# PSUM of the main path moved from two rotating tags to eight named banks handed out in code order, with the score phase and attention schedule regrouped around them

A Trainium2 kernel in Tile, reviewed for correctness before it was run.

## The reference

~~~python
import numpy as np
import jax
import jax.numpy as jnp
def _softmax(x, axis=-1):
    return jax.nn.softmax(x, axis=axis)
def _gelu(x):
    return jax.nn.gelu(x, approximate=True)
def _silu(x):
    return jax.nn.silu(x)
def _sigmoid(x):
    return jax.nn.sigmoid(x)
def _layernorm(x, axis=-1, eps=1e-5):
    m = jnp.mean(x, axis=axis, keepdims=True)
    v = jnp.var(x, axis=axis, keepdims=True)
    return (x - m) / jnp.sqrt(v + eps)
def _scatter_add(tgt, idx, src, axis=0):
    return tgt.at[idx].add(src)
def _segment_sum(src, seg, n):
    return jax.ops.segment_sum(src, seg, n)
kernel_name = 'mk_adj_preln_d1_adj_768_0c56ca'
def setup_inputs(seed: int = 0):
    np.random.seed(seed)
    _w = jnp.asarray
    def _rec_inputs():
        import jax
        import jax.numpy as jnp
        _gk = jax.random.key(seed)
        x = -0.0001538 + 1 * jax.random.normal(jax.random.fold_in(_gk, 1), (128, 128, 768), jnp.float32)
        _a = jax.random.bernoulli(jax.random.fold_in(_gk, 2), 0.125, (128, 128, 128))
        _af = _a.astype(jnp.float32)
        _af = _af * jax.random.uniform(jax.random.fold_in(_gk, 3), (128, 128, 128), jnp.float32, 0.05, 0.999992)
        adj = _af
        return x, adj
    x, adj = _rec_inputs()
    def _L0_gnn_setup():
        import jax, jax.numpy as jnp
        import numpy as np
        B, N, D, H = (8, 1024, 768, 12)
        HD = D // H
        def _split_heads(x):
            b, n, _ = x.shape
            return x.reshape(b, n, H, HD).transpose(0, 2, 1, 3)
        key = jax.random.key(seed)
        ks = jax.random.split(key, 10)
        input_graph = jax.random.normal(ks[0], (B, N, D), dtype=jnp.float32)
        u = jax.random.uniform(ks[1], (B, N, N), dtype=jnp.float32)
        keep = jax.random.uniform(ks[2], (B, N, N)) < 0.15
        adj = jnp.where(keep, u, 0.0)
        s = 1.0 / np.sqrt(D)
        Wq = jax.random.normal(ks[3], (D, D), dtype=jnp.float32) * s
        bq = jnp.zeros((D,), dtype=jnp.float32)
        Wk = jax.random.normal(ks[4], (D, D), dtype=jnp.float32) * s
        bk = jnp.zeros((D,), dtype=jnp.float32)
        Wv = jax.random.normal(ks[5], (D, D), dtype=jnp.float32) * s
        bv = jnp.zeros((D,), dtype=jnp.float32)
        beta = jnp.asarray(0.1, dtype=jnp.float32)
        return {'input_graph': input_graph, 'adj': adj, 'Wq': Wq, 'bq': bq, 'Wk': Wk, 'bk': bk, 'Wv': Wv, 'bv': bv, 'beta': beta}
    _L0_gnn_all = _L0_gnn_setup()
    _L0_gnn_in = {k: v for k, v in _L0_gnn_all.items() if k in ('Wq', 'bq', 'Wk', 'bk', 'Wv', 'bv', 'beta', )}
    del _L0_gnn_all
    return {
        "x": x,
        "adj": adj,
        "L0_gnn_Wq": _L0_gnn_in["Wq"],
        "L0_gnn_bq": _L0_gnn_in["bq"],
        "L0_gnn_Wk": _L0_gnn_in["Wk"],
        "L0_gnn_bk": _L0_gnn_in["bk"],
        "L0_gnn_Wv": _L0_gnn_in["Wv"],
        "L0_gnn_bv": _L0_gnn_in["bv"],
        "L0_gnn_beta": _L0_gnn_in["beta"],
    }
def reference(x, adj, L0_gnn_Wq, L0_gnn_bq, L0_gnn_Wk, L0_gnn_bk, L0_gnn_Wv, L0_gnn_bv, L0_gnn_beta):
    import jax
    import jax.numpy as jnp
    def _L0_gnn_ref(input_graph, adj, Wq, bq, Wk, bk, Wv, bv, beta):
        import jax, jax.numpy as jnp
        import numpy as np
        B, N, D, H = (8, 1024, 768, 12)
        HD = D // H
        def _split_heads(x):
            b, n, _ = x.shape
            return x.reshape(b, n, H, HD).transpose(0, 2, 1, 3)
        q = _split_heads(input_graph @ Wq + bq)
        k = _split_heads(input_graph @ Wk + bk)
        v = _split_heads(input_graph @ Wv + bv)
        scores = jnp.einsum('bhqd,bhkd->bhqk', q, k) / jnp.sqrt(jnp.asarray(HD, input_graph.dtype))
        adj_e = adj[:, None, :, :]
        scores = scores + beta * adj_e
        scores = jnp.where(adj_e > 0, scores, jnp.asarray(-9000000000000000.0, scores.dtype))
        probs = jax.nn.softmax(scores, axis=-1)
        out = jnp.einsum('bhqk,bhkd->bhqd', probs, v)
        return out.transpose(0, 2, 1, 3).reshape(input_graph.shape[0], input_graph.shape[1], D)
    h = jnp.maximum(_layernorm(x, axis=-1), 0.0)
    x = x + _L0_gnn_ref(h, adj, L0_gnn_Wq, L0_gnn_bq, L0_gnn_Wk, L0_gnn_bk, L0_gnn_Wv, L0_gnn_bv, L0_gnn_beta)
    return x
~~~

## The kernel before

This version passed the check below.

~~~python
import math
from contextlib import ExitStack
import concourse.bass as bass
import concourse.tile as tile
from concourse import mybir
from concourse.masks import make_identity
from concourse._compat import with_exitstack
F32 = mybir.dt.float32
I32 = mybir.dt.int32
U8 = mybir.dt.uint8
AF = mybir.ActivationFunctionType
ALU = mybir.AluOpType
AX = mybir.AxisListType
P = 128
HEADS = 12
GRP = 4
EPS = 1e-5
MASKED = -9000000000000000.0
SCORE_CAP = 60.0
BIAS_CAP = 20.0
SUM_CAP = 1e15
TINY = 1e-30
@with_exitstack
def kernel_body(
    ctx: ExitStack,
    tc: tile.TileContext,
    x: bass.AP,
    adj: bass.AP,
    wq: bass.AP,
    bq: bass.AP,
    wk: bass.AP,
    bk: bass.AP,
    wv: bass.AP,
    bv: bass.AP,
    beta: bass.AP,
    out: bass.AP,
):
    nc = tc.nc
    keep = ctx.enter_context(tc.tile_pool(name="keep", bufs=1))
    bad = keep.tile([1, 1], I32, name="bad")
    args = (x, adj, wq, bq, wk, bk, wv, bv, beta, out)
    direct(tc, *args, bad)
    again = nc.values_load(bad[0:1, 0:1])
    with tc.If(again > 0):
        general(tc, *args)
PRODUCTS = (
    ("S9", "T9", "c", (((1, 1), -1),)),
    ("A10", "T12", "a", (((1, 0), -1),)),
    ("S10", "T10", "b", (((1, 0), 1),)),
    ("S2", "T2", "c", (((0, 1), -1),)),
    ("S8", "B12", "d", (((1, 1), -1), ((1, 2), 1))),
    ("S6", "T6", "a", (((0, 0), -1),)),
    ("S3", "B01", "c", (((0, 2), -1),)),
    ("S7", "T7", "b", (((0, 0), 1),)),
    ("A12", "T4", "d", (((1, 0), -1),)),
    ("S14", "B21", "c", (((0, 1), 1),)),
    ("S0", "T0", "a", (((0, 2), 1),)),
    ("A01", "T13", "b", (((0, 1), 1),)),
    ("A02", "T1", "c", (((0, 0), 1),)),
    ("S5", "B22", "a", (((1, 2), 1),)),
    ("S11", "T11", "b", (((1, 1), 1),)),
)
SUMS_A = (
    ("S9", "A01", "A10", 1), ("S10", "A11", "A12", 1), ("S2", "A10", "A00", -1), ("S8", "A10", "A11", 1),
    ("S6", "S2", "A02", 1), ("S3", "A00", "A01", 1), ("S7", "A01", "S10", -1), ("S14", "S7", "A02", 1),
    ("S0", "A00", "A02", -1), ("S5", "A12", "S6", -1), ("S11", "A11", "A01", -1),
)
SUMS_B = (
    ("T9", "-B01", "B12", -1), ("T2", "B01", "B02", 1), ("T2", "T2", "B22", 1), ("T10", "B10", "B12", 1),
    ("T0", "B00", "B02", 1), ("T12", "-B00", "B12", -1), ("T6", "T0", "B22", 1), ("T7", "T10", "B21", -1),
    ("T1", "T6", "B20", 1), ("T1", "T1", "B21", -1), ("T4", "T10", "B20", -1), ("T11", "B11", "B12", 1),
    ("T11", "T11", "B21", -1), ("T13", "B11", "B01", -1), ("T13", "T13", "T10", -1),
)
HOME = {"B00": "T12", "B10": "T10", "B02": "T0", "B20": "T4", "B11": "T13"}
SLICES = ("qk0", "v", "qk1")
LAST = (0, 1, 2, 3, 5, 7, 6, 10, 11, 9, 4, 12, 8, 13, 14)
HT_AT = {"A01": 0, "A00": 1, "A11": 2, "A02": 3, "A10": 4, "A12": 9}
SUMS_AT = (5, 9, 6, 6, 7, 8, 9, 10, 11, 13, 14)
@with_exitstack
def direct(ctx, tc, x, adj, wq, bq, wk, bk, wv, bv, beta, out, bad):
    nc = tc.nc
    B, N, D = x.shape
    HD = D // HEADS
    NC = D // P
    NG = B // GRP
    W = GRP * N
    H2 = W // 2
    VH = D // 2
    VE = HD + 1
    ISCALE = math.sqrt(HD)
    SQ = 32
    NB = P // SQ
    QD = D // NB
    assert N == P and 2 * HD == P and B % GRP == 0 and W == 512 and NC == 6 and GRP == 4
    const = ctx.enter_context(tc.tile_pool(name="const", bufs=1))
    work = ctx.enter_context(tc.tile_pool(name="work", bufs=4))
    stat = ctx.enter_context(tc.tile_pool(name="stat", bufs=4))
    psum = ctx.enter_context(tc.tile_pool(name="psum", bufs=4, space=bass.MemoryType.PSUM))
    xg, A, biasT, vt, qk = {}, {}, {}, {}, {}
    def load_x(G, g, engines):
        t = xg[G, g] = work.tile([P, NB, QD], F32, tag="x", name=f"x_{G}_{g}")
        src = x[G * GRP + g].rearrange("(b i) (a f) -> a i b f", i=SQ, a=NB)
        for a in range(NB):
            engines[a % len(engines)].dma_start(t[a * SQ:(a + 1) * SQ], src[a])
    for g in range(GRP):
        load_x(0, g, (nc.sync, nc.scalar))
    ident = const.tile([P, P], F32, name="ident")
    make_identity(nc, ident)
    fold = const.tile([P, SQ], F32, name="fold")
    nc.vector.tensor_reduce(fold, ident.rearrange("p (a i) -> p i a", i=SQ), AX.X, ALU.add)
    mean8 = const.tile([P, NB, SQ], F32, name="mean8")
    made = nc.vector.tensor_scalar(mean8, fold[:, None, :].to_broadcast([P, NB, SQ]), -0.125, None, op0=ALU.mult)
    nhalf = const.tile([P, 1], F32, name="nhalf")
    nc.gpsimd.memset(nhalf, -0.5)
    ones = const.tile([P, 1], F32, name="ones")
    nc.gpsimd.memset(ones, 1.0)
    seen = const.tile([P, 2, 2 * GRP], F32, name="seen")
    nc.gpsimd.memset(seen, 0.0)
    seen_b = const.tile([P, GRP], F32, name="seen_b")
    nc.gpsimd.memset(seen_b, 0.0)
    vring = [const.tile([P, 2 * GRP, VE], F32, name=f"v{i}") for i in range(7)]
    for v in vring:
        nc.gpsimd.memset(v[:, :, HD:VE], 1.0)
    nv = [0]
    wt = {}
    def load_block(sl, k, j, t):
        def part(w, at, n):
            return w.rearrange("(p c) n -> p c n", c=NC)[:, 2 * k:2 * k + 2, at:at + n]
        if sl == "v":
            nc.sync.dma_start(t, part(wv, j * 2 * P, 2 * P))
        else:
            oc = j + 3 * int(sl[2])
            for i, w in enumerate((wq, wk)):
                nc.sync.dma_start(t[:, :, i * P:(i + 1) * P], part(w, oc * P, P))
    def load_weights(sl):
        for b in [f"B{k}{j}" for j in range(3) for k in range(3)]:
            t = const.tile([P, 2, H2], F32, name=f"{sl}_{HOME.get(b, b)}")
            load_block(sl, int(b[1]), int(b[2]), t)
            wt[sl, b] = t
    def sum_weights(sl, n):
        name, a, b, sign = SUMS_B[n]
        if (sl, name) not in wt:
            raw = [r for r, home in HOME.items() if home == name]
            wt[sl, name] = wt[sl, raw[0]] if raw else const.tile([P, 2, H2], F32, name=f"{sl}_{name}")
        if a[0] == "-":
            nc.vector.scalar_tensor_tensor(wt[sl, name], wt[sl, a[1:]], -1.0, wt[sl, b], op0=ALU.mult,
                                           op1=ALU.add if sign > 0 else ALU.subtract)
        else:
            nc.vector.tensor_tensor(wt[sl, name], wt[sl, a], wt[sl, b], ALU.add if sign > 0 else ALU.subtract)
    load_weights("qk0")
    beta_c = const.tile([P, 1], F32, name="beta_c")
    nc.scalar.dma_start(beta_c, beta[None, :].to_broadcast([P, 1]))
    nc.gpsimd.tensor_scalar(beta_c, beta_c, ISCALE, None, op0=ALU.mult)
    bqk = const.tile([P, 2, NC], F32, name="bqk")
    with nc.allow_non_contiguous_dma(reason="two biases of one row each"):
        nc.scalar.dma_start(bqk[:, 0, :], bq.rearrange("(c p) -> p c", p=P))
        nc.scalar.dma_start(bqk[:, 1, :], bk.rearrange("(c p) -> p c", p=P))
    bv_b = const.tile([P, D], F32, name="bv_b")
    st, pm, rstd, shift = {}, {}, {}, {}
    def stats(G, g):
        if G not in st:
            st[G] = stat.tile([P, GRP * NB, nc.vector.BN_STATS_DIM], F32, tag="st", name=f"st_{G}", bufs=2)
        for b in range(NB):
            nc.vector.bn_stats(st[G][:, g * NB + b, :], xg[G, g][:, b, :])
    def halves(G, lo, hi, n):
        return st[G].rearrange("p b (h m) -> p b h m", h=2)[:, lo:hi, :, n]
    def moments_1(G, lo, hi):
        n = hi - lo
        pm[G, lo] = psum.tile([P, 2, n, 2], F32, tag="at", name=f"pm_{G}_{lo}")
        for q in range(0, P, HD):
            nc.tensor.matmul(pm[G, lo][q:q + HD, 0], mean8.rearrange("p a i -> p (a i)")[:, q:q + HD],
                             halves(G, lo, hi, 1), start=True, stop=True)
        mean = stat.tile([P, n], F32, tag="mean", name=f"mean_{G}_{lo}", bufs=2)
        nc.vector.tensor_reduce(mean, pm[G, lo][:, 0], AX.X, ALU.add)
        d = stat.tile([P, n, 2], F32, tag="dev", name=f"dev_{G}_{lo}", bufs=2)
        nc.vector.tensor_tensor(d, halves(G, lo, hi, 1), mean[:, :, None].to_broadcast([P, n, 2]), ALU.add)
        nc.vector.tensor_tensor(d, d, d, ALU.mult)
        nc.vector.scalar_tensor_tensor(d, halves(G, lo, hi, 2), 2.0 / QD, d, op0=ALU.mult, op1=ALU.add)
        return mean, d
    squares = {}
    def moments_2(G, lo, hi, mean, d):
        n = hi - lo
        for q in range(0, P, HD):
            squares[0] = nc.tensor.matmul(pm[G, lo][q:q + HD, 1], mean8.rearrange("p a i -> p (a i)")[:, q:q + HD],
                                          d, start=True, stop=True)
        ve = stat.tile([P, n], F32, tag="ve", name=f"ve_{G}_{lo}", bufs=2)
        nc.vector.tensor_reduce(ve, pm[G, lo][:, 1], AX.X, ALU.add)
        nc.vector.tensor_scalar(ve, ve, -1.0, EPS, op0=ALU.mult, op1=ALU.add)
        r = stat.tile([P, n], F32, tag="rstd", name=f"rstd_{G}_{lo}", bufs=2)
        nc.gpsimd.tensor_tensor(r, ve, nhalf.to_broadcast([P, n]), ALU.pow)
        t = stat.tile([P, n], F32, tag="shift", name=f"shift_{G}_{lo}", bufs=2)
        shifted = nc.gpsimd.tensor_tensor(t, mean, r, ALU.mult)
        for b in range(lo, hi):
            rstd[G, b], shift[G, b] = r[:, b - lo:b - lo + 1], t[:, b - lo:b - lo + 1]
        return shifted
    def norm(G, g):
        for b in range(NB):
            t = xg[G, g][:, b, :]
            n = g * NB + b
            nc.scalar.activation(t, t, AF.Relu, bias=shift[G, n], scale=rstd[G, n])
    def to_hT(G, r, k):
        name = f"A{r}{k}"
        t = A[G, name] = work.tile([P, 2, H2], F32, tag=name, name=f"{name}_{G}", bufs=1 + (name in ("A01", "A02")))
        for g in range(2):
            src = xg[G, 2 * r + g].rearrange("p b (j c) -> p c b j", c=NC)[:, 2 * k:2 * k + 2]
            last = nc.vector.transpose(t[:, :, g * N:(g + 1) * N].rearrange("p c (b i) -> p c b i", i=SQ), src)
        return last
    def sum_acts(G, n):
        name, a, b, sign = SUMS_A[n]
        t = work.tile([P, 2, H2], F32, tag=name, name=f"{name}_{G}", bufs=1)
        nc.vector.tensor_tensor(t, A[G, a], A[G, b], ALU.add if sign > 0 else ALU.subtract)
        A[G, name] = t
    def load_adj(G):
        t = work.tile([P, GRP, NB, SQ], F32, tag="adj", name=f"adj_{G}", bufs=1)
        src = adj[G * GRP:(G + 1) * GRP].rearrange("g (b i) (a j) -> a i (g b) j", i=SQ, a=NB)
        for a in range(NB):
            nc.sync.dma_start(t[a * SQ:(a + 1) * SQ].rearrange("p g b j -> p (g b) j"), src[a])
        return t
    def bias_1(G, raw):
        a = work.tile([P, GRP, N], F32, tag="adjT", name=f"adjT_{G}", bufs=1)
        nc.vector.transpose(a, raw.rearrange("p g b j -> p g (b j)"))
        kp = work.tile([P, GRP, N], U8, tag="kp", name=f"kp_{G}", bufs=1)
        nc.vector.tensor_scalar(kp, a, 0.0, None, op0=ALU.is_gt)
        nc.vector.tensor_scalar(a, a, beta_c, BIAS_CAP * ISCALE, op0=ALU.mult, op1=ALU.min)
        t = biasT[G] = work.tile([P, GRP, N], F32, tag="biasT", name=f"biasT_{G}", bufs=2)
        nc.gpsimd.memset(t, MASKED)
        nc.vector.copy_predicated(t, kp, a)
        nc.scalar.activation(a, a, AF.Square)
        return a
    def bias_2(G, a):
        bm = stat.tile([P, GRP], F32, tag="bm", name=f"bm_{G}", bufs=1)
        nc.vector.tensor_reduce(bm, a, AX.X, ALU.max)
        nc.vector.tensor_tensor(seen_b, seen_b, bm, ALU.max)
    banks, added = {}, {}
    def product(G, sl, n):
        an, bn, chain, uses = PRODUCTS[n]
        first = all(p[2] != chain for p in PRODUCTS[:n])
        if first:
            banks[chain] = psum.tile([P, 2, H2], F32, tag="mm", name=f"p{chain}_{G}_{sl}")
        p = banks[chain]
        a, b = A[G, an], wt[sl, bn]
        for i in range(2):
            for c in range(2):
                if sl == "v":
                    lhs, rhs = a[:, c, i * N:(i + 1) * N], b[:, c, :]
                else:
                    lhs, rhs = b[:, c, i * P:(i + 1) * P], a[:, c, :]
                for q in range(0, P, HD):
                    nc.tensor.matmul(p[q:q + HD, i, :], lhs[:, q:q + HD], rhs, start=(first and i == 0 and c == 0),
                                     stop=(c == 1), skip_group_check=True)
        for (r, j), sign in uses:
            key = (G, sl, r, j)
            if sl == "v":
                got = p.rearrange("p g (h d) -> p (g h) d", d=HD)
                if key not in vt:
                    vt[key] = vring[nv[0] % len(vring)]
                    nv[0] += 1
                    o4 = vt[key].rearrange("p (g h) e -> p g h e", g=2)[:, :, :, 0:HD]
                    bias = bv_b[:, j * 2 * P:(j + 1) * 2 * P].rearrange("p (h d) -> p h d", d=HD)
                    added[G] = nc.vector.tensor_tensor(o4, bias[:, None, :, :].to_broadcast([P, 2, 4, HD]),
                                                        p.rearrange("p g (h d) -> p g h d", d=HD),
                                                        ALU.add if sign > 0 else ALU.subtract)
                else:
                    o = vt[key][:, :, 0:HD]
                    added[G] = nc.vector.tensor_tensor(o, o, got, ALU.add if sign > 0 else ALU.subtract)
            elif key not in qk:
                t = qk[key] = work.tile([P, 2, H2], F32, tag="qk", name=f"{sl}_{G}_{r}_{j}", bufs=10)
                oc = j + 3 * int(sl[2])
                for i in range(2):
                    nc.scalar.activation(t[:, i, :], p[:, i, :], AF.Identity, bias=bqk[:, i, oc:oc + 1],
                                         scale=float(sign))
            else:
                t = qk[key]
                added[G] = nc.vector.tensor_tensor(t, t, p, ALU.add if sign > 0 else ALU.subtract)
    es, xo = {}, {}
    def scores(G, oc):
        u, j = oc // 3, oc % 3
        t = xo[G, oc] = work.tile([P, GRP, P], F32, tag="xo", name=f"xo_{G}_{oc}", bufs=3)
        nc.sync.dma_start(t, x[G * GRP:(G + 1) * GRP, :, oc * P:(oc + 1) * P].rearrange("g n d -> n g d"))
        ps = [psum.tile([P, GRP, N], F32, tag="at", name=f"sc_{G}_{oc}_{i}") for i in range(2)]
        for g in range(GRP):
            t = qk[G, f"qk{u}", g // 2, j]
            at = slice((g % 2) * N, (g % 2 + 1) * N)
            for i in range(2):
                r = slice(i * HD, (i + 1) * HD)
                for k in range(0, N, HD):
                    nc.tensor.matmul(ps[i][k:k + HD, g, :], t[r, 1, at][:, k:k + HD], t[r, 0, at],
                                     start=True, stop=True)
        for i in range(2):
            e = es[G, oc, i] = work.tile([P, GRP, N], F32, tag="e", name=f"e_{G}_{oc}_{i}")
            nc.vector.scalar_tensor_tensor(e, ps[i], SCORE_CAP * ISCALE, biasT[G], op0=ALU.min, op1=ALU.add)
            nc.scalar.activation(e, e, AF.Exp, scale=1.0 / ISCALE)
    def weigh(G, oc, r, pa, o):
        sm = stat.tile([P, 4, 1], F32, tag="sm", name=f"sm_{G}_{oc}_{r}")
        nc.vector.tensor_scalar(sm, pa[:, :, HD:VE], TINY, None, op0=ALU.max)
        rs = stat.tile([P, 4, 1], F32, tag="rs", name=f"rs_{G}_{oc}_{r}")
        nc.vector.reciprocal(rs, sm)
        nc.vector.tensor_mul(o, pa[:, :, 0:HD], rs.to_broadcast([P, 4, HD]))
        for i, t in enumerate((sm, rs)):
            s = seen[:, i, 4 * r:4 * r + 4]
            nc.vector.tensor_tensor(s, s, t.rearrange("p b e -> p (b e)"), ALU.max)
    def attend(G, oc):
        o = work.tile([P, 2, 4, HD], F32, tag="o", name=f"o_{G}_{oc}", bufs=2)
        for r in range(2):
            pa = psum.tile([P, 4, VE], F32, tag="at", name=f"av_{G}_{oc}_{r}")
            for g in range(2):
                for i in range(2):
                    h = 2 * oc + i
                    for q in range(0, P, HD):
                        nc.tensor.matmul(pa[q:q + HD, 2 * g + i, :], es[G, oc, i][:, 2 * r + g, q:q + HD],
                                         vt[G, "v", r, h // 4][:, 4 * g + h % 4, :], start=True, stop=True)
            weigh(G, oc, r, pa, o[:, r])
        t = xo[G, oc]
        nc.gpsimd.tensor_add(t, t, o.rearrange("p a (b j) d -> p (a b) (j d)", j=2))
        nc.sync.dma_start(out[G * GRP:(G + 1) * GRP, :, oc * P:(oc + 1) * P].rearrange("g n d -> n g d"), t)
    def scores_half(G, oc, r):
        u, j = oc // 3, oc % 3
        g0 = G * GRP + 2 * r
        t = xo[G, oc, r] = work.tile([P, 2, P], F32, tag="xo", name=f"xo_{G}_{oc}_{r}", bufs=3)
        nc.sync.dma_start(t, x[g0:g0 + 2, :, oc * P:(oc + 1) * P].rearrange("g n d -> n g d"))
        ps = [psum.tile([P, 2, N], F32, tag="at", name=f"sc_{G}_{oc}_{r}_{i}") for i in range(2)]
        t = qk[G, f"qk{u}", r, j]
        for g in range(2):
            for i in range(2):
                h = slice(i * HD, (i + 1) * HD)
                for k in range(0, N, HD):
                    nc.tensor.matmul(ps[i][k:k + HD, g, :], t[h, 1, g * N + k:g * N + k + HD],
                                     t[h, 0, g * N:(g + 1) * N], start=True, stop=True)
        e = es[G, oc, r] = work.tile([P, 2, 2, N], F32, tag="e", name=f"e_{G}_{oc}_{r}")
        for i in range(2):
            nc.vector.scalar_tensor_tensor(e[:, i], ps[i], SCORE_CAP * ISCALE, biasT[G][:, 2 * r:2 * r + 2, :],
                                           op0=ALU.min, op1=ALU.add)
            nc.scalar.activation(e[:, i], e[:, i], AF.Exp, scale=1.0 / ISCALE)
    def attend_half(G, oc, r):
        o = work.tile([P, 4, HD], F32, tag="o", name=f"o_{G}_{oc}_{r}", bufs=2)
        pa = psum.tile([P, 4, VE], F32, tag="at", name=f"av_{G}_{oc}_{r}")
        for g in range(2):
            for i in range(2):
                h = 2 * oc + i
                for q in range(0, P, HD):
                    nc.tensor.matmul(pa[q:q + HD, 2 * g + i, :], es[G, oc, r][:, i, g, q:q + HD],
                                     vt[G, "v", r, h // 4][:, 4 * g + h % 4, :], start=True, stop=True)
        weigh(G, oc, r, pa, o)
        t = xo[G, oc, r]
        nc.vector.tensor_add(t, t, o.rearrange("p (b j) d -> p b (j d)", j=2))
        g0 = G * GRP + 2 * r
        nc.sync.dma_start(out[g0:g0 + 2, :, oc * P:(oc + 1) * P].rearrange("g n d -> n g d"), t)
    def attention(G, u):
        todo = {}
        for i in range(3):
            todo.setdefault(1 + 4 * i, []).append(lambda oc=3 * u + i: scores(G, oc))
            todo.setdefault(5 + 4 * i, []).insert(0, lambda oc=3 * u + i: attend(G, oc))
        return todo
    def slice_of(G, sl, todo, order=range(len(PRODUCTS))):
        for at, n in enumerate(order):
            product(G, sl, n)
            for f in todo.get(at, ()):
                f()
    def plain_slice(G, sl, todo):
        n = 0
        for r in range(2):
            for j in range(3):
                p = psum.tile([P, 2, H2], F32, tag="mm", name=f"plain_{G}_{r}_{j}")
                for k in range(3):
                    a, b = A[G, f"A{r}{k}"], wt[sl, f"B{k}{j}"]
                    for i in range(2):
                        for c in range(2):
                            nc.tensor.matmul(p[:, i, :], b[:, c, i * P:(i + 1) * P], a[:, c, :],
                                             start=(k == 0 and i == 0 and c == 0), stop=(c == 1),
                                             skip_group_check=True)
                    if k == 2:
                        t = qk[G, sl, r, j] = work.tile([P, 2, H2], F32, tag="qk", name=f"{sl}_{G}_{r}_{j}", bufs=10)
                        oc = j + 3 * int(sl[2])
                        for i in range(2):
                            nc.scalar.activation(t[:, i, :], p[:, i, :], AF.Identity, bias=bqk[:, i, oc:oc + 1])
                    for f in todo.get(n, ()):
                        f()
                    n += 1
    adj_0 = load_adj(0)
    nc.sync.dma_start(bv_b, bv[None, :].to_broadcast([P, D]))
    load_weights("v")
    PARTS = (((0, NB), (NB, 2 * NB)), ((2 * NB, 4 * NB),))
    first = {}
    def half(r, step):
        for lo, hi in PARTS[r]:
            graphs = range(lo // NB, hi // NB)
            if step == 0:
                for g in graphs:
                    stats(0, g)
            elif step == 1:
                first[lo] = moments_1(0, lo, hi)
            else:
                first["pool"] = moments_2(0, lo, hi, *first[lo])
                for g in graphs:
                    norm(0, g)
        if step == 2:
            for k in range(3):
                first["dve"] = to_hT(0, r, k)
    def after(f, *args):
        with tc.issue_after(first["dve"].ins), tc.issue_after(first["pool"].ins):
            return f(*args)
    with tc.issue_after(made.ins):
        for step in range(3):
            half(0, step)
    with tc.issue_after(squares[0].ins):
        warm = psum.tile([P, P], F32, tag="mm", name="warm")
        for n in range(10):
            nc.tensor.matmul(warm, ident, ident, start=True, stop=True)
    def behind_adds(f, *args):
        with tc.issue_after(added[0].ins):
            return f(*args)
    for G in range(NG):
        todo = attention(G - 1, 1) if G else {}
        def then(n, f):
            todo.setdefault(n, []).append(f)
        if G + 1 < NG:
            for g in range(GRP):
                then(6, lambda g=g: load_x(G + 1, g, (nc.sync,)))
                if G:
                    then(11 + g, lambda g=g: stats(G + 1, g))
        if not G:
            load_weights("qk1")
            with tc.issue_after(first["dve"].ins):
                half(1, 0)
            then(1, lambda: half(1, 1))
            then(2, lambda: half(1, 2))
            for n in range(len(SUMS_A)):
                then(n + 5, lambda n=n: after(sum_acts, 0, n))
            for n in range(len(SUMS_B)):
                then(n // 2 + 5, lambda n=n: after(sum_weights, "v", n))
            plain_slice(0, "qk0", todo)
        else:
            if G == 1:
                for n in range(8, len(SUMS_B)):
                    then(n - 8, lambda n=n: sum_weights("qk0", n))
            slice_of(G, "qk0", todo)
        todo = {}
        if G + 1 < NG:
            got = []
            at = 1 if G else 6
            for g in range(GRP):
                if not G:
                    then(g, lambda g=g: stats(G + 1, g))
                then(at + 5 + g, lambda g=g: norm(G + 1, g))
            then(at, lambda: got.extend(moments_1(G + 1, 0, GRP * NB)))
            then(at + 2, lambda: moments_2(G + 1, 0, GRP * NB, *got[:2]))
            if G:
                then(8, lambda: got.append(bias_1(G + 1, load_adj(G + 1))))
                then(12, lambda: bias_2(G + 1, got[2]))
            else:
                for n in range(len(SUMS_B)):
                    then(n, lambda n=n: behind_adds(sum_weights, "qk1", n))
                then(10, lambda: bias_2(0, behind_adds(bias_1, 0, adj_0)))
        slice_of(G, "v", todo)
        todo = attention(G, 0)
        def transposes(n):
            with tc.issue_after(added[G].ins):
                to_hT(G + 1, int(n[1]), int(n[2]))
        if not G:
            for n in range(8):
                then(n, lambda n=n: behind_adds(sum_weights, "qk0", n))
            then(13, lambda: bias_2(1, behind_adds(bias_1, 1, load_adj(1))))
        if G + 1 < NG:
            for n, at in HT_AT.items():
                then(at, lambda n=n: transposes(n))
            for n, at in enumerate(SUMS_AT):
                then(at, lambda n=n: sum_acts(G + 1, n))
        if G + 1 < NG:
            slice_of(G, "qk1", todo)
            continue
        todo = {}
        for at, f, *args in (
            (0, scores, 0), (3, attend, 0), (3, scores, 1), (6, attend, 1), (6, scores, 2), (9, attend, 2),
            (9, scores_half, 5, 0), (10, scores_half, 4, 0), (11, attend_half, 5, 0), (12, scores_half, 3, 0),
            (12, attend_half, 4, 0), (13, scores_half, 3, 1), (13, attend_half, 3, 0), (14, scores_half, 5, 1),
            (14, attend_half, 3, 1), (14, scores_half, 4, 1), (14, attend_half, 5, 1), (14, attend_half, 4, 1),
        ):
            then(at, lambda f=f, args=args: f(G, *args))
        slice_of(G, "qk1", todo, LAST)
    worst = stat.tile([P, 3], F32, tag="worst", name="worst", bufs=1)
    nc.vector.tensor_reduce(worst[:, 0:2], seen, AX.X, ALU.max)
    nc.vector.tensor_reduce(worst[:, 2:3], seen_b, AX.X, ALU.max)
    over = stat.tile([P, 3], F32, tag="over", name="over", bufs=1)
    nc.vector.tensor_scalar(over[:, 0:2], worst[:, 0:2], SUM_CAP, None, op0=ALU.is_gt)
    nc.vector.tensor_scalar(over[:, 2:3], worst[:, 2:3], (BIAS_CAP * ISCALE) ** 2, None, op0=ALU.is_ge)
    pf = psum.tile([P, 4], F32, tag="mm", name="pf")
    nc.tensor.matmul(pf[0:1, 0:3], ones, over, start=True, stop=True)
    n_bad = stat.tile([1, 1], F32, tag="nbad", name="nbad", bufs=1)
    nc.vector.tensor_reduce(n_bad, pf[0:1, 0:3], AX.X, ALU.max)
    nc.vector.tensor_copy(bad, n_bad)
@with_exitstack
def general(ctx, tc, x, adj, wq, bq, wk, bk, wv, bv, beta, out):
    nc = tc.nc
    B, N, D = x.shape
    HD = D // HEADS
    NC = D // P
    VH = D // 2
    SCALE = 1.0 / math.sqrt(HD)
    const = ctx.enter_context(tc.tile_pool(name="gconst", bufs=1))
    work = ctx.enter_context(tc.tile_pool(name="gwork", bufs=2))
    psum = ctx.enter_context(tc.tile_pool(name="gpsum", bufs=1, space=bass.MemoryType.PSUM))
    ident = const.tile([P, P], F32, name="g_ident")
    make_identity(nc, ident)
    nhalf = const.tile([P, 1], F32, name="g_nhalf")
    nc.gpsimd.memset(nhalf, -0.5)
    beta_c = const.tile([P, 1], F32, name="g_beta")
    nc.sync.dma_start(beta_c, beta[None, :].to_broadcast([P, 1]))
    bq_c = const.tile([P, NC], F32, name="g_bq")
    bk_c = const.tile([P, NC], F32, name="g_bk")
    with nc.allow_non_contiguous_dma(reason="two biases of one row each"):
        nc.sync.dma_start(bq_c, bq.rearrange("(c p) -> p c", p=P))
        nc.sync.dma_start(bk_c, bk.rearrange("(c p) -> p c", p=P))
    bv_b = const.tile([P, D], F32, name="g_bv")
    nc.sync.dma_start(bv_b, bv[None, :].to_broadcast([P, D]))
    w_sb = {}
    for name, src in (("wq", wq), ("wk", wk), ("wv", wv)):
        w_sb[name] = const.tile([P, NC, D], F32, name=f"g_{name}")
        nc.sync.dma_start(w_sb[name], src.rearrange("(c p) d -> p c d", p=P))
    with tc.For_i(0, B, 1) as b:
        xg = work.tile([P, D], F32, tag="x", name="g_x")
        nc.sync.dma_start(xg, x[bass.ds(b, 1)].rearrange("b n d -> (b n) d"))
        a = work.tile([P, N], F32, tag="a", name="g_a")
        nc.sync.dma_start(a, adj[bass.ds(b, 1)].rearrange("b q k -> (b q) k"))
        bias = work.tile([P, N], F32, tag="bias", name="g_bias")
        nc.vector.tensor_scalar(bias, a, beta_c, None, op0=ALU.mult)
        kp = work.tile([P, N], U8, tag="kp", name="g_kp")
        nc.vector.tensor_scalar(kp, a, 0.0, None, op0=ALU.is_gt)
        st = work.tile([P, 2, nc.vector.BN_STATS_DIM], F32, tag="st", name="g_st")
        for s in range(2):
            nc.vector.bn_stats(st[:, s, :], xg[:, s * VH:(s + 1) * VH])
        mv = work.tile([P, nc.vector.BN_AGGR_DIM], F32, tag="mv", name="g_mv")
        nc.vector.bn_aggr(mv, st)
        ve = work.tile([P, 1], F32, tag="ve", name="g_ve")
        nc.vector.tensor_scalar(ve, mv[:, 1:2], EPS, None, op0=ALU.add)
        rstd = work.tile([P, 1], F32, tag="rstd", name="g_rstd")
        nc.gpsimd.tensor_tensor(rstd, ve, nhalf, ALU.pow)
        xn = work.tile([P, D], F32, tag="xn", name="g_xn")
        nc.vector.tensor_scalar(xn, xg, mv[:, 0:1], rstd, op0=ALU.subtract, op1=ALU.mult)
        hT = work.tile([P, NC, N], F32, tag="hT", name="g_hT")
        for c in range(NC):
            pt = psum.tile([P, N], F32, tag="pt", name=f"g_pt{c}")
            nc.tensor.transpose(pt, xn[:, c * P:(c + 1) * P], ident)
            nc.scalar.activation(hT[:, c, :], pt, AF.Relu)
        v = work.tile([P, D], F32, tag="v", name="g_v")
        for s in range(2):
            pv = psum.tile([P, VH], F32, tag="pv", name=f"g_pv{s}")
            for c in range(NC):
                nc.tensor.matmul(pv, hT[:, c, :], w_sb["wv"][:, c, s * VH:(s + 1) * VH],
                                 start=(c == 0), stop=(c == NC - 1))
            nc.vector.tensor_add(v[:, s * VH:(s + 1) * VH], pv, bv_b[:, s * VH:(s + 1) * VH])
        for oc in range(NC):
            pq = psum.tile([P, N], F32, tag="pq", name=f"g_pq{oc}")
            pk = psum.tile([P, N], F32, tag="pk", name=f"g_pk{oc}")
            for p, name in ((pq, "wq"), (pk, "wk")):
                for c in range(NC):
                    nc.tensor.matmul(p, w_sb[name][:, c, oc * P:(oc + 1) * P], hT[:, c, :],
                                     start=(c == 0), stop=(c == NC - 1))
            qT = work.tile([P, N], F32, tag="q", name=f"g_q{oc}")
            kT = work.tile([P, N], F32, tag="k", name=f"g_k{oc}")
            nc.vector.tensor_scalar(qT, pq, bq_c[:, oc:oc + 1], SCALE, op0=ALU.add, op1=ALU.mult)
            nc.scalar.activation(kT, pk, AF.Identity, bias=bk_c[:, oc:oc + 1])
            for j in range(2):
                r = slice(j * HD, (j + 1) * HD)
                h = 2 * oc + j
                sc = psum.tile([P, N], F32, tag="sc", name=f"g_sc{h}")
                nc.tensor.matmul(sc, qT[r, :], kT[r, :], start=True, stop=True)
                t = work.tile([P, N], F32, tag="t", name=f"g_t{h}")
                nc.gpsimd.memset(t, MASKED)
                nc.vector.tensor_add(sc, sc, bias)
                nc.vector.copy_predicated(t, kp, sc)
                nmax = work.tile([P, 1], F32, tag="nmax", name=f"g_nmax{h}")
                nc.vector.tensor_reduce(nmax, t, AX.X, ALU.max, negate=True)
                sm = work.tile([P, 1], F32, tag="sm", name=f"g_sm{h}")
                nc.scalar.activation(t, t, AF.Exp, bias=nmax, accum_out=sm)
                rs = work.tile([P, 1], F32, tag="rs", name=f"g_rs{h}")
                nc.vector.reciprocal(rs, sm)
                pp = psum.tile([P, N], F32, tag="pp", name=f"g_pp{h}")
                nc.tensor.transpose(pp, t, ident)
                pT = work.tile([P, N], F32, tag="pT", name=f"g_pT{h}")
                nc.scalar.copy(pT, pp)
                pa = psum.tile([P, HD], F32, tag="pa", name=f"g_pa{h}")
                nc.tensor.matmul(pa, pT, v[:, h * HD:(h + 1) * HD], start=True, stop=True)
                nc.vector.scalar_tensor_tensor(xg[:, h * HD:(h + 1) * HD], pa, rs, xg[:, h * HD:(h + 1) * HD],
                                               op0=ALU.mult, op1=ALU.add)
        nc.sync.dma_start(out[bass.ds(b, 1)].rearrange("b n d -> (b n) d"), xg)
_INS = ['x', 'adj', 'L0_gnn_Wq', 'L0_gnn_bq', 'L0_gnn_Wk', 'L0_gnn_bk', 'L0_gnn_Wv', 'L0_gnn_bv', 'L0_gnn_beta']
_OUTS = [((128, 128, 768), 'float32')]
def kernel(**inputs):
    import numpy as _np
    import concourse.bacc as _bacc
    import concourse.tile as _tile
    from concourse import mybir as _mybir
    from concourse.bass_utils import run_bass_kernel_spmd as _run
    nc = _bacc.Bacc("TRN2", target_bir_lowering=False, num_devices=1)
    arrays, args = {}, []
    for name in _INS:
        a = _np.ascontiguousarray(inputs[name])
        a = a.reshape(a.shape or (1,))
        arrays[f"in_{name}_dram"] = a
        args.append(nc.dram_tensor(f"in_{name}_dram", a.shape, _mybir.dt.from_np(a.dtype), kind="ExternalInput").ap())
    for i, (shape, dtype) in enumerate(_OUTS):
        dt = _mybir.dt.from_np(_np.dtype(dtype))
        args.append(nc.dram_tensor(f"out_{i}_dram", shape, dt, kind="ExternalOutput").ap())
    with _tile.TileContext(nc) as tc:
        kernel_body(tc, *args)
    r = _run(nc, [arrays], core_ids=[0])
    got = tuple(r.results[0][f"out_{i}_dram"] for i in range(len(_OUTS)))
    return got[0]
~~~

## The change

The change replaces the two four-slot PSUM tags with eight persistent bank tiles. They pass through a first-in first-out list using `take` and `give`, so any phase can use any free bank. Scores for three head pairs are now issued together into six banks, early in the slice after their q and k are ready, and the weighted sums follow later at `AV_AT`. Finishing the scores early lets the `qk` ring shrink from ten slots to eight, which pays for growing the `e` ring from four to six. The residual loads move to `load_xo`, shortly before they are used.

~~~diff
--- before.py
+++ after.py
@@ -1,5 +1,6 @@
 import math
+from collections import deque
 from contextlib import ExitStack
 import concourse.bass as bass
 import concourse.tile as tile
 from concourse import mybir
@@ -72,8 +73,10 @@
     ("T11", "T11", "B21", -1), ("T13", "B11", "B01", -1), ("T13", "T13", "T10", -1),
 )
 HOME = {"B00": "T12", "B10": "T10", "B02": "T0", "B20": "T4", "B11": "T13"}
 SLICES = ("qk0", "v", "qk1")
+SC_AT = 1
+AV_AT = (5, 8, 11)
 LAST = (0, 1, 2, 3, 5, 7, 6, 10, 11, 9, 4, 12, 8, 13, 14)
 HT_AT = {"A01": 0, "A00": 1, "A11": 2, "A02": 3, "A10": 4, "A12": 9}
 SUMS_AT = (5, 9, 6, 6, 7, 8, 9, 10, 11, 13, 14)
 @with_exitstack
@@ -94,9 +97,11 @@
     assert N == P and 2 * HD == P and B % GRP == 0 and W == 512 and NC == 6 and GRP == 4
     const = ctx.enter_context(tc.tile_pool(name="const", bufs=1))
     work = ctx.enter_context(tc.tile_pool(name="work", bufs=4))
     stat = ctx.enter_context(tc.tile_pool(name="stat", bufs=4))
-    psum = ctx.enter_context(tc.tile_pool(name="psum", bufs=4, space=bass.MemoryType.PSUM))
+    psum = ctx.enter_context(tc.tile_pool(name="psum", bufs=1, space=bass.MemoryType.PSUM))
+    free = deque(psum.tile([P, W], F32, name=f"bank{i}") for i in range(8))
+    take, give = free.popleft, free.append
     xg, A, biasT, vt, qk = {}, {}, {}, {}, {}
     def load_x(G, g, engines):
         t = xg[G, g] = work.tile([P, NB, QD], F32, tag="x", name=f"x_{G}_{g}")
         src = x[G * GRP + g].rearrange("(b i) (a f) -> a i b f", i=SQ, a=NB)
@@ -165,9 +170,10 @@
     def halves(G, lo, hi, n):
         return st[G].rearrange("p b (h m) -> p b h m", h=2)[:, lo:hi, :, n]
     def moments_1(G, lo, hi):
         n = hi - lo
-        pm[G, lo] = psum.tile([P, 2, n, 2], F32, tag="at", name=f"pm_{G}_{lo}")
+        bank = pm[G, lo, "bank"] = take()
+        pm[G, lo] = bank[:, 0:4 * n].rearrange("p (s b h) -> p s b h", s=2, h=2)
         for q in range(0, P, HD):
             nc.tensor.matmul(pm[G, lo][q:q + HD, 0], mean8.rearrange("p a i -> p (a i)")[:, q:q + HD],
                              halves(G, lo, hi, 1), start=True, stop=True)
         mean = stat.tile([P, n], F32, tag="mean", name=f"mean_{G}_{lo}", bufs=2)
@@ -184,8 +190,9 @@
             squares[0] = nc.tensor.matmul(pm[G, lo][q:q + HD, 1], mean8.rearrange("p a i -> p (a i)")[:, q:q + HD],
                                           d, start=True, stop=True)
         ve = stat.tile([P, n], F32, tag="ve", name=f"ve_{G}_{lo}", bufs=2)
         nc.vector.tensor_reduce(ve, pm[G, lo][:, 1], AX.X, ALU.add)
+        give(pm[G, lo, "bank"])
         nc.vector.tensor_scalar(ve, ve, -1.0, EPS, op0=ALU.mult, op1=ALU.add)
         r = stat.tile([P, n], F32, tag="rstd", name=f"rstd_{G}_{lo}", bufs=2)
         nc.gpsimd.tensor_tensor(r, ve, nhalf.to_broadcast([P, n]), ALU.pow)
         t = stat.tile([P, n], F32, tag="shift", name=f"shift_{G}_{lo}", bufs=2)
@@ -231,14 +238,15 @@
         bm = stat.tile([P, GRP], F32, tag="bm", name=f"bm_{G}", bufs=1)
         nc.vector.tensor_reduce(bm, a, AX.X, ALU.max)
         nc.vector.tensor_tensor(seen_b, seen_b, bm, ALU.max)
     banks, added = {}, {}
-    def product(G, sl, n):
+    def product(G, sl, n, order):
         an, bn, chain, uses = PRODUCTS[n]
-        first = all(p[2] != chain for p in PRODUCTS[:n])
+        mine = [i for i in order if PRODUCTS[i][2] == chain]
+        first = n == mine[0]
         if first:
-            banks[chain] = psum.tile([P, 2, H2], F32, tag="mm", name=f"p{chain}_{G}_{sl}")
-        p = banks[chain]
+            banks[chain] = take()
+        p = banks[chain].rearrange("p (i w) -> p i w", i=2)
         a, b = A[G, an], wt[sl, bn]
         for i in range(2):
             for c in range(2):
                 if sl == "v":
@@ -263,34 +271,40 @@
                 else:
                     o = vt[key][:, :, 0:HD]
                     added[G] = nc.vector.tensor_tensor(o, o, got, ALU.add if sign > 0 else ALU.subtract)
             elif key not in qk:
-                t = qk[key] = work.tile([P, 2, H2], F32, tag="qk", name=f"{sl}_{G}_{r}_{j}", bufs=10)
+                t = qk[key] = work.tile([P, 2, H2], F32, tag="qk", name=f"{sl}_{G}_{r}_{j}", bufs=8)
                 oc = j + 3 * int(sl[2])
                 for i in range(2):
                     nc.scalar.activation(t[:, i, :], p[:, i, :], AF.Identity, bias=bqk[:, i, oc:oc + 1],
                                          scale=float(sign))
             else:
                 t = qk[key]
                 added[G] = nc.vector.tensor_tensor(t, t, p, ALU.add if sign > 0 else ALU.subtract)
+        if n == mine[-1]:
+            give(banks.pop(chain))
     es, xo = {}, {}
-    def scores(G, oc):
-        u, j = oc // 3, oc % 3
+    def load_xo(G, oc):
         t = xo[G, oc] = work.tile([P, GRP, P], F32, tag="xo", name=f"xo_{G}_{oc}", bufs=3)
         nc.sync.dma_start(t, x[G * GRP:(G + 1) * GRP, :, oc * P:(oc + 1) * P].rearrange("g n d -> n g d"))
-        ps = [psum.tile([P, GRP, N], F32, tag="at", name=f"sc_{G}_{oc}_{i}") for i in range(2)]
-        for g in range(GRP):
-            t = qk[G, f"qk{u}", g // 2, j]
-            at = slice((g % 2) * N, (g % 2 + 1) * N)
+    def scores(G, u):
+        order = (3 * u, 3 * u + 2, 3 * u + 1)
+        ps = {(oc, i): take() for oc in order for i in range(2)}
+        for oc in order:
+            for g in range(GRP):
+                t = qk[G, f"qk{u}", g // 2, oc % 3]
+                at = slice((g % 2) * N, (g % 2 + 1) * N)
+                for i in range(2):
+                    r = slice(i * HD, (i + 1) * HD)
+                    for k in range(0, N, HD):
+                        nc.tensor.matmul(ps[oc, i][k:k + HD, g * N:(g + 1) * N], t[r, 1, at][:, k:k + HD], t[r, 0, at],
+                                         start=True, stop=True)
             for i in range(2):
-                r = slice(i * HD, (i + 1) * HD)
-                for k in range(0, N, HD):
-                    nc.tensor.matmul(ps[i][k:k + HD, g, :], t[r, 1, at][:, k:k + HD], t[r, 0, at],
-                                     start=True, stop=True)
-        for i in range(2):
-            e = es[G, oc, i] = work.tile([P, GRP, N], F32, tag="e", name=f"e_{G}_{oc}_{i}")
-            nc.vector.scalar_tensor_tensor(e, ps[i], SCORE_CAP * ISCALE, biasT[G], op0=ALU.min, op1=ALU.add)
-            nc.scalar.activation(e, e, AF.Exp, scale=1.0 / ISCALE)
+                e = es[G, oc, i] = work.tile([P, GRP, N], F32, tag="e", name=f"e_{G}_{oc}_{i}", bufs=6)
+                nc.vector.scalar_tensor_tensor(e, ps[oc, i].rearrange("p (g n) -> p g n", g=GRP), SCORE_CAP * ISCALE,
+                                               biasT[G], op0=ALU.min, op1=ALU.add)
+                give(ps[oc, i])
+                nc.scalar.activation(e, e, AF.Exp, scale=1.0 / ISCALE)
     def weigh(G, oc, r, pa, o):
         sm = stat.tile([P, 4, 1], F32, tag="sm", name=f"sm_{G}_{oc}_{r}")
         nc.vector.tensor_scalar(sm, pa[:, :, HD:VE], TINY, None, op0=ALU.max)
         rs = stat.tile([P, 4, 1], F32, tag="rs", name=f"rs_{G}_{oc}_{r}")
@@ -301,79 +315,86 @@
             nc.vector.tensor_tensor(s, s, t.rearrange("p b e -> p (b e)"), ALU.max)
     def attend(G, oc):
         o = work.tile([P, 2, 4, HD], F32, tag="o", name=f"o_{G}_{oc}", bufs=2)
         for r in range(2):
-            pa = psum.tile([P, 4, VE], F32, tag="at", name=f"av_{G}_{oc}_{r}")
+            bank = take()
+            pa = bank[:, 0:4 * VE].rearrange("p (b e) -> p b e", e=VE)
             for g in range(2):
                 for i in range(2):
                     h = 2 * oc + i
                     for q in range(0, P, HD):
                         nc.tensor.matmul(pa[q:q + HD, 2 * g + i, :], es[G, oc, i][:, 2 * r + g, q:q + HD],
                                          vt[G, "v", r, h // 4][:, 4 * g + h % 4, :], start=True, stop=True)
             weigh(G, oc, r, pa, o[:, r])
+            give(bank)
         t = xo[G, oc]
         nc.gpsimd.tensor_add(t, t, o.rearrange("p a (b j) d -> p (a b) (j d)", j=2))
         nc.sync.dma_start(out[G * GRP:(G + 1) * GRP, :, oc * P:(oc + 1) * P].rearrange("g n d -> n g d"), t)
     def scores_half(G, oc, r):
         u, j = oc // 3, oc % 3
         g0 = G * GRP + 2 * r
         t = xo[G, oc, r] = work.tile([P, 2, P], F32, tag="xo", name=f"xo_{G}_{oc}_{r}", bufs=3)
         nc.sync.dma_start(t, x[g0:g0 + 2, :, oc * P:(oc + 1) * P].rearrange("g n d -> n g d"))
-        ps = [psum.tile([P, 2, N], F32, tag="at", name=f"sc_{G}_{oc}_{r}_{i}") for i in range(2)]
+        ps = [take() for i in range(2)]
         t = qk[G, f"qk{u}", r, j]
         for g in range(2):
             for i in range(2):
                 h = slice(i * HD, (i + 1) * HD)
                 for k in range(0, N, HD):
-                    nc.tensor.matmul(ps[i][k:k + HD, g, :], t[h, 1, g * N + k:g * N + k + HD],
+                    nc.tensor.matmul(ps[i][k:k + HD, g * N:(g + 1) * N], t[h, 1, g * N + k:g * N + k + HD],
                                      t[h, 0, g * N:(g + 1) * N], start=True, stop=True)
-        e = es[G, oc, r] = work.tile([P, 2, 2, N], F32, tag="e", name=f"e_{G}_{oc}_{r}")
+        e = es[G, oc, r] = work.tile([P, 2, 2, N], F32, tag="e", name=f"e_{G}_{oc}_{r}", bufs=6)
         for i in range(2):
-            nc.vector.scalar_tensor_tensor(e[:, i], ps[i], SCORE_CAP * ISCALE, biasT[G][:, 2 * r:2 * r + 2, :],
+            nc.vector.scalar_tensor_tensor(e[:, i], ps[i][:, 0:2 * N].rearrange("p (g n) -> p g n", g=2), SCORE_CAP * ISCALE, biasT[G][:, 2 * r:2 * r + 2, :],
                                            op0=ALU.min, op1=ALU.add)
+            give(ps[i])
             nc.scalar.activation(e[:, i], e[:, i], AF.Exp, scale=1.0 / ISCALE)
     def attend_half(G, oc, r):
         o = work.tile([P, 4, HD], F32, tag="o", name=f"o_{G}_{oc}_{r}", bufs=2)
-        pa = psum.tile([P, 4, VE], F32, tag="at", name=f"av_{G}_{oc}_{r}")
+        bank = take()
+        pa = bank[:, 0:4 * VE].rearrange("p (b e) -> p b e", e=VE)
         for g in range(2):
             for i in range(2):
                 h = 2 * oc + i
                 for q in range(0, P, HD):
                     nc.tensor.matmul(pa[q:q + HD, 2 * g + i, :], es[G, oc, r][:, i, g, q:q + HD],
                                      vt[G, "v", r, h // 4][:, 4 * g + h % 4, :], start=True, stop=True)
         weigh(G, oc, r, pa, o)
+        give(bank)
         t = xo[G, oc, r]
         nc.vector.tensor_add(t, t, o.rearrange("p (b j) d -> p b (j d)", j=2))
         g0 = G * GRP + 2 * r
         nc.sync.dma_start(out[g0:g0 + 2, :, oc * P:(oc + 1) * P].rearrange("g n d -> n g d"), t)
     def attention(G, u):
         todo = {}
-        for i in range(3):
-            todo.setdefault(1 + 4 * i, []).append(lambda oc=3 * u + i: scores(G, oc))
-            todo.setdefault(5 + 4 * i, []).insert(0, lambda oc=3 * u + i: attend(G, oc))
+        for i, oc in enumerate((3 * u, 3 * u + 2, 3 * u + 1)):
+            todo.setdefault(AV_AT[i] - 3, []).append(lambda oc=oc: load_xo(G, oc))
+            todo.setdefault(AV_AT[i], []).append(lambda oc=oc: attend(G, oc))
         return todo
     def slice_of(G, sl, todo, order=range(len(PRODUCTS))):
         for at, n in enumerate(order):
-            product(G, sl, n)
+            product(G, sl, n, order)
             for f in todo.get(at, ()):
                 f()
     def plain_slice(G, sl, todo):
         n = 0
         for r in range(2):
             for j in range(3):
-                p = psum.tile([P, 2, H2], F32, tag="mm", name=f"plain_{G}_{r}_{j}")
+                bank = take()
+                p = bank.rearrange("p (i w) -> p i w", i=2)
                 for k in range(3):
                     a, b = A[G, f"A{r}{k}"], wt[sl, f"B{k}{j}"]
                     for i in range(2):
                         for c in range(2):
                             nc.tensor.matmul(p[:, i, :], b[:, c, i * P:(i + 1) * P], a[:, c, :],
                                              start=(k == 0 and i == 0 and c == 0), stop=(c == 1),
                                              skip_group_check=True)
                     if k == 2:
-                        t = qk[G, sl, r, j] = work.tile([P, 2, H2], F32, tag="qk", name=f"{sl}_{G}_{r}_{j}", bufs=10)
+                        t = qk[G, sl, r, j] = work.tile([P, 2, H2], F32, tag="qk", name=f"{sl}_{G}_{r}_{j}", bufs=8)
                         oc = j + 3 * int(sl[2])
                         for i in range(2):
                             nc.scalar.activation(t[:, i, :], p[:, i, :], AF.Identity, bias=bqk[:, i, oc:oc + 1])
+                        give(bank)
                     for f in todo.get(n, ()):
                         f()
                     n += 1
     adj_0 = load_adj(0)
@@ -402,18 +423,21 @@
     with tc.issue_after(made.ins):
         for step in range(3):
             half(0, step)
     with tc.issue_after(squares[0].ins):
-        warm = psum.tile([P, P], F32, tag="mm", name="warm")
+        warm = take()
         for n in range(10):
-            nc.tensor.matmul(warm, ident, ident, start=True, stop=True)
+            nc.tensor.matmul(warm[:, 0:P], ident, ident, start=True, stop=True)
+        give(warm)
     def behind_adds(f, *args):
         with tc.issue_after(added[0].ins):
             return f(*args)
     for G in range(NG):
         todo = attention(G - 1, 1) if G else {}
         def then(n, f):
             todo.setdefault(n, []).append(f)
+        if G:
+            todo.setdefault(SC_AT, []).insert(0, lambda: scores(G - 1, 1))
         if G + 1 < NG:
             for g in range(GRP):
                 then(6, lambda g=g: load_x(G + 1, g, (nc.sync,)))
                 if G:
@@ -433,9 +457,9 @@
             if G == 1:
                 for n in range(8, len(SUMS_B)):
                     then(n - 8, lambda n=n: sum_weights("qk0", n))
             slice_of(G, "qk0", todo)
-        todo = {}
+        todo = {SC_AT: [lambda: scores(G, 0)]} if G else {}
         if G + 1 < NG:
             got = []
             at = 1 if G else 6
             for g in range(GRP):
@@ -452,8 +476,10 @@
                     then(n, lambda n=n: behind_adds(sum_weights, "qk1", n))
                 then(10, lambda: bias_2(0, behind_adds(bias_1, 0, adj_0)))
         slice_of(G, "v", todo)
         todo = attention(G, 0)
+        if not G:
+            todo.setdefault(SC_AT, []).insert(0, lambda: scores(0, 0))
         def transposes(n):
             with tc.issue_after(added[G].ins):
                 to_hT(G + 1, int(n[1]), int(n[2]))
         if not G:
@@ -469,9 +495,9 @@
             slice_of(G, "qk1", todo)
             continue
         todo = {}
         for at, f, *args in (
-            (0, scores, 0), (3, attend, 0), (3, scores, 1), (6, attend, 1), (6, scores, 2), (9, attend, 2),
+            (0, load_xo, 0), (0, load_xo, 1), (0, load_xo, 2), (0, attend, 0), (2, attend, 2), (4, attend, 1),
             (9, scores_half, 5, 0), (10, scores_half, 4, 0), (11, attend_half, 5, 0), (12, scores_half, 3, 0),
             (12, attend_half, 4, 0), (13, scores_half, 3, 1), (13, attend_half, 3, 0), (14, scores_half, 5, 1),
             (14, attend_half, 3, 1), (14, scores_half, 4, 1), (14, attend_half, 5, 1), (14, attend_half, 4, 1),
         ):
@@ -482,9 +508,9 @@
     nc.vector.tensor_reduce(worst[:, 2:3], seen_b, AX.X, ALU.max)
     over = stat.tile([P, 3], F32, tag="over", name="over", bufs=1)
     nc.vector.tensor_scalar(over[:, 0:2], worst[:, 0:2], SUM_CAP, None, op0=ALU.is_gt)
     nc.vector.tensor_scalar(over[:, 2:3], worst[:, 2:3], (BIAS_CAP * ISCALE) ** 2, None, op0=ALU.is_ge)
-    pf = psum.tile([P, 4], F32, tag="mm", name="pf")
+    pf = take()
     nc.tensor.matmul(pf[0:1, 0:3], ones, over, start=True, stop=True)
     n_bad = stat.tile([1, 1], F32, tag="nbad", name="nbad", bufs=1)
     nc.vector.tensor_reduce(n_bad, pf[0:1, 0:3], AX.X, ALU.max)
     nc.vector.tensor_copy(bad, n_bad)
~~~

## The check

The check is the build for the chip, then a run in the instruction-level simulator with its race detector on. The run must end, and the outputs must be finite and agree with the reference within bounds. The ways it can end:

A. it passes
B. a data race: two accesses to the same memory (SBUF, PSUM or DRAM) that nothing orders, a PSUM bank conflict among them
C. a semaphore race: a wait that different increments can meet, or an increment or clear that is not ordered with a wait and can change what the wait sees
D. deadlock or hang: instructions wait on each other for ever, whether the build finds the cycle, the simulator stops, or the run times out
E. NaN or inf turns up in an output or on the way
F. wrong values: finite, but they differ from the reference by more than the check allows
G. a read of memory that was never written or still holds another tile's data, or an access out of bounds
H. the build refuses the kernel: no space, an operand or instruction that the hardware rules do not allow, or a check of the builder such as low-precision accumulation
I. the chip stops the program with an error

## The review, before the run

**Bank list.** `psum.tile([P, W], F32, name=f"bank{i}")` gives eight 2 KiB tiles, which is all of PSUM. The pool has `bufs=1` and no tag, like the `vring` tiles of the passing version, so each name is its own slot. No other `psum.tile` call remains in `direct`. The pool closes before `general` opens its seven banks.

**Empty-list risk.** `take` on an empty deque would stop the build, and `scores` takes six at once.
- It runs after the product at position 1. Products 0 and 1 have opened chains c and a, so 2 + 6 = 8, exactly full.
- In the "v" slice, `moments_1` is also at position 1, but `then` appends it behind `scores`, which has already given its six back.
- In the "qk0" and "qk1" slices, `scores` is inserted at index 0 and no moments bank is open.
- Elsewhere the peak is four chains plus one moments bank, one attend bank or two `scores_half` banks, so at most 6.
- Chains close at products 12, 13, 14 and 8 through `n == mine[-1]`, in both the plain order and `LAST`. Nothing leaks between slices.

**Reuse in flight.** Every `give` follows the last traced read: after the reduce in `moments_2`, after `weigh`, after the `scalar_tensor_tensor`, and after all uses in `product`. The next writer of the same tile therefore gets a tracked dependency. Tile serialises same-bank pairs of two engines within a tensor, so a matmul into columns 0:256 also waits for a reader of 256:512. The passing version already needed this, because chained products rewrite a bank that ACT reads in two halves.

**Accumulation bits.** `start=(first and i == 0 and c == 0)` clears the bank for both partition halves, and i = 1 then overwrites. The PSUM page of the Trainium skill says a start clears bits over the whole bank and the written quadrants, leaving data alone. Score and attend groups each start and stop in one matmul, so clearing neighbouring bits is harmless. `first` now follows `order`; each chain keeps ascending order in `LAST`.

**`qk` with 8 slots.** This is the place that deserves the least trust.
- Six tiles are live when the next q/k slice starts. Products 0 and 1 add (1,1) and (1,0), making 8, and then `scores` is the last reader of the old six.
- Product 2 reuses (1,0). Product 3 is the first to need a freed slot, and its release depends only on earlier code.
- For G ≥ 1, `qk0` is consumed in the "v" slice, before `qk1` begins. For G = 0 it is consumed at position 1 of "qk1", again 6 + 2.
- In the last group only the six `qk1` tiles are live.

**`e` with 6 slots.** Each `scores` call fills six, and the three attends drain them before the next call. In the last group the attends at 0, 2 and 4 precede the first `scores_half` at 9, and there are exactly six half tiles.

**`xo` with 3 slots.** Loads at 2, 5 and 8 meet attends at 5, 8 and 11. The last group loads three and drains them before position 9. After that at most two or three are live.

**Other lifetimes.** `biasT[G]` exists before each `scores(G, ...)`: G = 0 at "v" position 10, G = 1 at "qk1" position 13, later groups in the previous "v" slice. Two slots suffice because `scores(G-1, 1)` comes before `bias_1(G+1)`. `vt` is complete before any attend.

**Deadlock.** `issue_after` edges, bank reuse and slot releases all point backwards in code order. No cycle was found.

**Shapes and space.** 4n columns split into 2 × n × 2, 4·65 = 260 ≤ 512, and half scores use 256. All columns read were written by the current holder. SBUF is unchanged: minus two and plus two 2 KiB tiles. The `es` keys of `scores` and `scores_half` do not collide, because `scores(G, 1)` never runs for the last group.

**Numerics.** The operations are the same; only head order and timing differ.

Chances: A 0.87, B 0.03, C 0.01, D 0.04, E 0.01, F 0.02, G 0.01, H 0.01, I 0.00.

Forecast: A.

## The result

The version passed the check.

## An earlier try

An earlier version of this change produced NaN or inf:

~~~text
output 0 (128, 128, 768): relative error nan (under 2e-2 is asked for); farthest at (0, 0, 0): nan for -2.8153374195098877; 8126464 of 12582912 elements are not finite
~~~

From that version to this one:

~~~diff
--- before.py
+++ after.py
@@ -367,7 +367,7 @@
     def attention(G, u):
         todo = {}
         for i, oc in enumerate((3 * u, 3 * u + 2, 3 * u + 1)):
-            todo[AV_AT[i] - 3] = [lambda oc=oc: load_xo(G, oc)]
+            todo.setdefault(AV_AT[i] - 3, []).append(lambda oc=oc: load_xo(G, oc))
             todo.setdefault(AV_AT[i], []).append(lambda oc=oc: attend(G, oc))
         return todo
     def slice_of(G, sl, todo, order=range(len(PRODUCTS))):
~~~

## Which parts matter

Each of these was run through the same check:

- the change without its part at lines 363 to 408 (from `p = psum.tile([P, 2, H2], F32, tag="mm", name=f"plain_{G}_{r}_{j}")`) of the kernel before: was refused by the build ("AssertionError: In a pool, same tags must have the same bufs, align_bytes and offset, but bufs 8 != 10 or align_bytes 32 != 32 or offset None != None for qk /   line 43, in kernel_body: direct(tc, *args, bad) /   line 492, in direct: slice_of(G, "qk1", todo)")

## Why

**The dictionary of steps, which an earlier try settles.** `attention` places loads at `AV_AT[i] - 3` and attends at `AV_AT[i]`. With `AV_AT = (5, 8, 11)`, the loads fall on keys 2, 5 and 8 and the attends on 5, 8 and 11, so keys 5 and 8 are used twice.

The earlier try wrote `todo[AV_AT[i] - 3] = [lambda oc=oc: load_xo(G, oc)]`. On the second pass this replaced the list at 5, which held the attend of pair 3u. On the third pass it replaced the list at 8, which held the attend of pair 3u + 2. Only pair 3u + 1 was ever weighed and stored.

The count fits exactly. Groups 0 to 30 take both halves through `attention`, so each loses four of its six column blocks. The last group uses its own explicit list and loses none. One block is 4·128·128 = 65536 elements, and 31·4·65536 = 8126464, the number reported as not finite. Element (0, 0, 0) is in block 0 of group 0, one of the lost ones. The simulator fills memory that was never written with NaN, so the NaN comes from missing stores, not from arithmetic. `todo.setdefault(AV_AT[i] - 3, []).append(...)` keeps both steps, and with that line alone changed the version passed.

**Eight banks.** `take` pops from a deque of eight. `scores` takes six at once, after position 1, when chains c and a hold two, so the list is exactly empty. In the "v" slice `moments_1` also sits at position 1. It comes second because the list starts as `{SC_AT: [lambda: scores(G, 0)]}` and `then` appends. Moments first, or `SC_AT = 2` with chain b open as well, would ask for a ninth bank and fail while the kernel is traced (not run).

**Reuse of a bank.** Each `give` follows the last traced read, for example `give(ps[oc, i])` after the `scalar_tensor_tensor`. The next holder writes the same tile, so the tracked dependency orders its matmul behind that read. The list itself orders nothing on the machine; it fixes only which bank each holder gets. A `give` traced before the read, with another holder's `take` and write traced between the two, would let that holder overwrite the scores in code order (not run).

**Eight `qk` slots.** When a q/k slice begins its products, at most six earlier tiles are live. Products 0 and 1 add two. `scores` then reads the old six, before product 3 needs a ninth tile at `(0, 1)`. With the scores after product 3, and banks enough for them, that product would wait for a slot whose last reader comes after it in code (not run).

**One size for one tag.** Both writers of the `qk` tag must name the same `bufs`. Without the part that begins in `plain_slice`, the build refused with "bufs 8 != 10". That run stopped at the assertion, so it does not show whether the old "mm" tiles would still have found PSUM beside the eight banks.

**Accumulation.** `first = n == mine[0]` follows the given order. `LAST` keeps each chain ascending (c is 0, 3, 6, 9, 12), so the start flag lands on the first product of each chain, as before.

The evidence does not settle whether the new schedule is faster, or how much slack `SC_AT` and the ring sizes have.

## On a chip

The simulator pass gives no timing on a chip and does not show the accuracy of the ScalarE functions there. All eight banks pass between TensorE writes and VectorE or ScalarE reads, and the PSUM page of the Trainium skill says that two engines in the same bank and quadrant at once raise an error and can return wrong data. Safety there rests on the generated waits that the race detector accepted; no run on a chip is shown.

## The review in hindsight

The forecast was right. The counts it rested on hold in the code: "2 + 6 = 8, exactly full", the order of `scores` before `moments_1` at position 1, and the finding that product 3 is the first to need a freed `qk` slot.

There is one real gap. The review wrote "Loads at 2, 5 and 8 meet attends at 5, 8 and 11" and used those numbers only to count `xo` slots. It did not say that keys 5 and 8 each receive two steps, nor that both survive because the line uses `setdefault(...).append`. A plain assignment there is what broke the earlier try, and the slot count would have come out fine all the same, since a dropped attend frees slots rather than needing them. The review also gave "least trust" to the `qk` ring; in the earlier try, the line that failed was in `attention`.

The review did not mention that the two `qk` allocation sites must agree on `bufs=8`. Here they do; the run with a part left out shows the build refusing when they do not.

## What to carry to other kernels

When a schedule is kept as lists in a dictionary, write out every key with real numbers and check that two steps on one key are both kept. Slot and bank counts need not reveal a step that was dropped. When an output holds NaN, divide the number of bad elements by the size of one stored block: a whole multiple is a reason to look for stores that were never issued, though stored blocks that are NaN throughout give the same kind of count. When the `bufs` of a shared tag changes, change every place that allocates that tag.
